# A change to a kernel

A Trainium2 kernel in raw Bass. Each change is traced through the code before it is run; then its result is given, and at the end why.

## The inputs

From the reference program:

~~~python
kernel_name = 'mk_xattn_ffn_d2_seqx_r8_58e187'
~~~

The reference program's inputs, by name, type and shape:

~~~text
x: float32 [32, 64, 256]
ctx_1024: float32 [32, 64, 128]
L0_xattn_Wq: float32 [256, 256]
L0_xattn_bq: float32 [256]
L0_xattn_Wk: float32 [128, 256]
L0_xattn_bk: float32 [256]
L0_xattn_Wv: float32 [128, 256]
L0_xattn_bv: float32 [256]
L0_xattn_Wkv_dca: float32 [128, 512]
L0_xattn_bkv_dca: float32 [512]
L0_xattn_qn_w: float32 [16]
L0_xattn_qn_b: float32 [16]
L0_xattn_kn_w: float32 [16]
L0_xattn_kn_b: float32 [16]
L0_xattn_kn_dca_w: float32 [16]
L0_xattn_kn_dca_b: float32 [16]
L0_xattn_Wo: float32 [256, 256]
L0_xattn_bo: float32 [256]
L0_ffn_gate_w: float32 [256, 768]
L0_ffn_up_w: float32 [256, 768]
L0_ffn_down_w: float32 [768, 256]
L0_ffn_gate_scale: float32 [768]
L0_ffn_up_scale: float32 [768]
L0_ffn_down_scale: float32 [256]
L1_xattn_Wq: float32 [256, 2048]
L1_xattn_Wk: float32 [128, 2048]
L1_xattn_Wv: float32 [128, 2048]
L1_xattn_Wo: float32 [2048, 256]
L1_xattn_gq: float32 [128]
L1_xattn_gk: float32 [128]
L1_ffn_w_gating: float32 [2, 256, 1024]
L1_ffn_w_linear: float32 [1024, 256]
~~~

## The kernel

This version passes the check below. Parts that the changes do not touch are left out, as marked.

~~~python
from contextlib import ExitStack
import numpy as np
import concourse.bass as bass
from concourse import mybir
F32 = mybir.dt.float32
F32R = mybir.dt.float32r
BF16 = mybir.dt.bfloat16
F8 = mybir.dt.float8e4
U32 = mybir.dt.uint32
U16 = mybir.dt.uint16
ALU = mybir.AluOpType
ACT = mybir.ActivationFunctionType
AX = mybir.AxisListType
P = 128
B, S, D, CD = 32, 64, 256, 128
ROWS = B * S
NT = ROWS // P
KD = D // P
PER = P // S
H = 16
LN_EPS = 1e-5
HD0 = D // H
DCA = 16
MAIN = S - DCA
QK_EPS = 1e-6
SCALE0 = HD0 ** -0.5
PAD = 32
GRP = P // PAD
PRM = 16
I0 = 768
J0 = I0 // P
GT = 4
GR = GT * P
NG = NT // GT
DH = 128
RMS_EPS = 1e-5
SCALE1 = DH ** 0.5
HC = 4
# ... lines 39 to 48 left out
W_CHUNK = 256
W0_CHUNKS = W0_COLS // W_CHUNK
W_PIECE = 1024
# ... lines 52 to 61 left out
def after(eng, sem, count):
    if isinstance(count, int) and count <= 0:
        return
    eng.wait_ge(sem, count)
# ... lines 66 to 75 left out
def live(i, n):
    return not isinstance(i, int) or 0 <= i < n
def build(nc, A, out):
# ... lines 79 to 83 left out
    with root:
        def sb(stack, name, shape, dt=F32):
            return stack.enter_context(nc.sbuf_tensor(name, shape, dt))
        def sem(name):
            return root.enter_context(nc.semaphore(name))
        banks = root.enter_context(nc.psum_tensor("banks", [P, 8 * 512], F32))
        bank = [banks[:, 512 * k:512 * (k + 1)] for k in range(8)]
        x_sb = sb(root, "x_sb", [P, NT, D])
        ident = sb(root, "ident", [P, P])
# ... lines 93 to 95 left out
        row_bn = sb(root, "row_bn", [P, NT, 6])
# ... lines 97 to 103 left out
        rnd = sb(root, "rnd", [P, 2, W_CHUNK])
# ... lines 105 to 115 left out
        w0_raw = sb(sr, "w0_raw", [P, W0_COLS])
# ... lines 117 to 123 left out
        w0 = sb(s0, "w0", [P, W0_COLS], F32R)
# ... lines 125 to 131 left out
        bo_bc = sb(sa, "bo_bc", [P, D])
        bqk = sb(sa, "bqk", [P, 2, D])
# ... lines 134 to 136 left out
        ssum = sb(sa, "ssum", [P, 2, H])
        cols = sb(sa, "cols", [P, KD, PRM])
        a_room = sb(sa, "a_room", [P, 64])
        a_xhat = sb(sa, "a_xhat", [P, 2, D])
        a_ctx = sb(sa, "a_ctx", [P, 2, CD])
# ... lines 142 to 145 left out
        prm = sb(sa, "prm", [P, D])
        b_room = sb(sa, "b_room", [P, 128])
        a_cT = sb(sa, "a_cT", [P, 2, 2, PER, S])
        qk_cent = sb(sa, "qk_cent", [P, 2, 2 * H, HD0])
# ... lines 150 to 152 left out
        kT0s = sb(sa, "kT0s", [P, KD * PER, 2, S])
        v_blk = sb(sa, "v_blk", [P, 2, PER, H // 2, 2 * HD0])
        prob = sb(sa, "prob", [P, 2, H, S])
        sinv = sb(sa, "sinv", [P, 2, 2, H])
        probT = sb(sa, "probT", [P, H // 2, P])
        oT = sb(sa, "oT", [P, KD, P])
        wo0 = sb(sa, "wo0", [P, KD, D])
# ... lines 160 to 187 left out
        f_xhat = sb(sf, "f_xhat", [P, GT, D])
# ... lines 189 to 222 left out
        wo_in, prm_in, bo_in, cols_done, cols_ready = sem("wo_in"), sem("prm_in"), sem("bo_in"), sem("cols_done"), sem("cols_ready")
        bv_ready, bo_done, bo_ready, row_negated, warm = sem("bv_ready"), sem("bo_done"), sem("bo_ready"), sem("row_negated"), sem("warm")
# ... lines 225 to 228 left out
        ctx_in = [sem("ctx_in0"), sem("ctx_in1")]
        xhat_ready = sem("xhat_ready")
        xT_done, xT_ready = sem("xT_done"), sem("xT_ready")
        qk_done, v_done = sem("qk_done"), sem("v_done")
        ln_steps = sem("ln_steps")
        sq_ready = sem("sq_ready")
        newton = sem("newton")
        scaled = sem("scaled")
        t_done, t_evac = sem("t_done"), sem("t_evac")
        v_ready = sem("v_ready")
        exp_ready, inv_ready, prob_ready = sem("exp_ready"), sem("inv_ready"), sem("prob_ready")
        pt_done, pt_evac = sem("pt_done"), sem("pt_evac")
        o_done, o_evac, y_done = sem("o_done"), sem("o_evac"), sem("y_done")
        x_biased, x_updated = sem("x_biased"), sem("x_updated")
        stored = sem("stored")
        cent_ready, sum_ready, max_ready, shifted = sem("cent_ready"), sem("sum_ready"), sem("max_ready"), sem("shifted")
        row_steps = sem("row_steps")
        s_group, centred = sem("s_group"), sem("centred")
        w0_in, sc_in = sem("w0_in"), sem("sc_in")
        magic_steps, w0_steps = sem("magic_steps"), sem("w0_steps")
        w1_hi_ready, w1_lo_ready = sem("w1_hi_ready"), sem("w1_lo_ready")
        f_xhat_ready, fT_done, fT_hi, fT_lo = sem("f_xhat_ready"), sem("fT_done"), sem("fT_hi"), sem("fT_lo")
        gate_done, up_done, down_done = sem("gate_done"), sem("up_done"), sem("down_done")
# ... lines 252 to 277 left out
            sem(n) for n in ("gate_b_ready", "gelu_ready", "up_b_ready", "hid_b_ready", "hid8_ready")]
        h_steps = sem("h_steps")
        d_rounded_y, d_updated = sem("d_rounded_y"), sem("d_updated")
        k_bank = (bank[1], bank[7])
        def ctx_bank(p):
            return bank[6 if p == 0 else 1][:, 2 * P:4 * P]
        def head_weights(eng, i):
            if i < TS:
                eng.wait_ge(w1_lo_ready, (KD * H * DH + (i + 1) * HC * DH) // W_CHUNK)
# ... lines 287 to 293 stand in the diff
        def newton_steps(pool, base, y, half, tmp):
            for n in range(0, NEWT_N, 4):
                if n:
                    pool.wait_ge(newton, base + n)
                pool.tensor_tensor(tmp, y, y, ALU.mult).then_inc(newton, 1)
                pool.wait_ge(newton, base + n + 1)
                pool.tensor_tensor(tmp, tmp, half, ALU.mult).then_inc(newton, 1)
                pool.wait_ge(newton, base + n + 2)
                pool.tensor_tensor(tmp, three_half[:, :].to_broadcast(tmp.shape), tmp, ALU.subtract).then_inc(newton, 1)
                pool.wait_ge(newton, base + n + 3)
                pool.tensor_tensor(y, y, tmp, ALU.mult).then_inc(newton, 1)
        def first_guess(dve, base, half, total, y, tmp):
            dve.tensor_scalar(half, total, 0.5 / HD0, 0.5 * QK_EPS, ALU.mult, ALU.add).then_inc(ln_steps, 1)
            dve.wait_ge(ln_steps, base + 1)
            dve.tensor_scalar(y.bitcast(U32), half.bitcast(U32), 1, None, ALU.logical_shift_right).then_inc(ln_steps, 1)
            dve.wait_ge(ln_steps, base + 2)
            dve.tensor_scalar(y.bitcast(U32), y.bitcast(U32), -1.0, RSQRT_MAGIC_HALF, ALU.mult, ALU.add).then_inc(ln_steps, 1)
# ... lines 311 to 313 left out
            dve.scalar_tensor_tensor(tmp, tmp, -1.0, half, ALU.mult, ALU.mult).then_inc(ln_steps, 1)
            dve.wait_ge(ln_steps, base + 5)
            dve.scalar_tensor_tensor(y, tmp, 1.5, y, ALU.add, ALU.mult).then_inc(ln_steps, 1)
        def weights_in(eng, g, j):
            u, chunks = J0 * g + j, W_PIECE // W_CHUNK
            if u % chunks == 0:
                eng.wait_ge(piece_in[u // chunks], 16)
# ... lines 321 to 324 left out
        def moments(dve, phase, t0, n):
            for t in range(t0, t0 + n):
                dve.wait_ge(row_steps, NT * phase + t + 1)
                dve.bn_aggr(row_stats[:, t, :], row_bn[:, t, :]).then_inc(row_aggr, 1)
        def roots(pool, phase, t0):
# ... lines 330 to 332 left out
            pool.tensor_tensor(row_v[:, :], row_stats[:, tiles, 1], row_eps[:, :].to_broadcast([P, GT]), ALU.add).then_inc(row_added, 1)
# ... lines 334 to 340 left out
        def key_bias(eng, b):
            main, dca = slice(b * S, b * S + MAIN), slice(b * S + MAIN, (b + 1) * S)
            for half, name in enumerate(("L0_xattn_bk", "L0_xattn_bv")):
                both = A[name].rearrange("(h two d) -> two h d", two=2, d=HD0)
                heads = slice(half * H // 2, (half + 1) * H // 2)
                eng.dma_start(bqk[main, 1, :].rearrange("p (h d) -> p h d", d=HD0)[:, heads, :], both[0].partition_broadcast(MAIN)).then_inc(bias_in, 16)
            eng.dma_start(bqk[dca, 1, :], A["L0_xattn_bkv_dca"][0:D].partition_broadcast(DCA)).then_inc(bias_in, 16)
        def parameter_rows(eng):
            for n, name in enumerate(("w", "b")):
                eng.dma_start(prm[n:n + 1, 0:P].rearrange("p (h d) -> p h d", d=HD0),
                              A["L0_xattn_qn_" + name].partition_broadcast(P // HD0).unsqueeze(0)).then_inc(prm_in, 16)
                for seg, kind in enumerate(("kn_", "kn_dca_")):
                    for odd in range(2):
                        r = key_row(seg, odd) + n
                        eng.dma_start(prm[r:r + 1, 0:P].rearrange("p (g two d) -> p two g d", two=2, d=HD0)[:, odd],
                                      A["L0_xattn_" + kind + name].partition_broadcast(GRP).unsqueeze(0)).then_inc(prm_in, 16)
# ... lines 357 to 361 left out
        BIAS_DMAS, PRM_DMAS, BV_ROW = 1 + 3 * PER, 2 + 8 + 3, 10
        def key_row(seg, odd):
            return 2 + 4 * seg + 2 * odd
        @block.sync
        def _(sp):
# ... lines 367 to 391 left out
            for piece in range(W_PIECES):
                cols = slice(piece * W_PIECE, (piece + 1) * W_PIECE)
                half = slice(piece % 2 * W_PIECE, (piece % 2 + 1) * W_PIECE)
# ... lines 395 to 403 left out
            def load_k(p):
                after(sp, z_done, TS * (p - 1))
                keys = ctx_rows[p * 2 * P:(p + 1) * 2 * P, :].rearrange("(a b r) d -> r a b d", a=2, b=PER)
                for half in range(2):
                    sp.dma_start(k_ctx[half * S:(half + 1) * S, p % 2, :, :, :], keys).then_inc(k_ctx_in[p % 2], 16)
            gu = [A["L1_ffn_w_gating"][s][k * P:(k + 1) * P, :] for k in range(KD) for s in range(2)]
            down = A["L1_ffn_w_linear"].rearrange("(j p) n -> j p n", p=P)
            def load_w2(c):
                per = I1 // W_CHUNK
                part = gu[c // per][:, c % per * W_CHUNK:(c % per + 1) * W_CHUNK] if c < 2 * KD * per else down[c - 2 * KD * per]
                after(sp, w2_ready, c - 1)
                sp.dma_start(w2_raw[:, c % 2, :], part).then_inc(w2_in[c % 2], 16)
# ... lines 416 to 419 left out
            sp.wait_ge(fT_done, NT // 2)
# ... lines 421 to 434 left out
            for g in range(NG):
                rows = slice(GT * g, GT * (g + 1))
                sp.wait_ge(d_updated, GT * (g + 1))
                sp.dma_start(out_dram[:, rows, :], x_sb[:, rows, :]).then_inc(stored, 16)
            sp.wait_ge(stored, NG * 16)
        @block.gpsimd
        def _(pool):
            pool.memset(prm[0:PRM, :], 0.0).then_inc(zeros, 1)
            pool.memset(ident[:, :], 0.0).then_inc(consts, 1)
# ... lines 444 to 449 left out
            pool.affine_select(out=ident[:, :], in_=ident[:, :], compare_op=ALU.not_equal, fill=1.0,
                               base=0, pattern=[[-1, P]], channel_multiplier=1).then_inc(consts, 1)
            pool.memset(a_cT[:], 0.0).then_inc(zeros, 1)
            pool.memset(v_blk[:], 0.0).then_inc(zeros, 1)
            roots(pool, 0, 0)
            def rounded(c):
                part = slice(c * W_CHUNK, (c + 1) * W_CHUNK)
                pool.wait_ge(w0_steps, 2 * c + 1)
                pool.tensor_tensor(w0[:, part], w0_raw[:, part], rnd[:, c % 2, :], ALU.subtract).then_inc(w0_steps, 1)
            def step(i, k):
                t = i + 1
                if live(t, NT):
                    pool.wait_ge(ln_steps, LN_N * (t + 1))
                    newton_steps(pool, NEWT_N * t, qk_rstd[:, t % 2, :], qk_half[:, t % 2, :], qk_tmp[:, t % 2, :])
                    pool.wait_ge(newton, NEWT_N * (t + 1))
# ... lines 465 to 489 stand in the diff
                    roots(pool, 1, i - 7)
            run_steps(A_FIRST, A_LAST, step)
            roots(pool, 1, NT - GT)
            def step(g, j, par):
                u = J0 * g + j
                cols = bass.ds(u * W_CHUNK, W_CHUNK)
                if j == 4 and g > 0:
                    roots(pool, 2, GT * (g - 1))
                weights_in(pool, g, j)
                pool.wait_ge(w1_hi_ready, u + 1)
                pool.tensor_tensor(w1_lo[:, cols], w1_raw[:, cols], w1_hi[:, cols].bitcast(F32), ALU.subtract).then_inc(w1_lo_ready, 1)
                pool.wait_ge(hid_hi_ready, u + 1)
                after(pool, down_done, u - 1)
                pool.tensor_tensor(hid_lo[:, par, :], hid[:, par, :], hid_hi[:, par, :].bitcast(F32), ALU.subtract).then_inc(hid_lo_ready, 1)
            run_groups(J0, step)
            def step(i, p, s):
                par = i % 2
                u = i - 3
                if live(u, NU):
                    pool.wait_ge(p_shifted, u + 1)
                    pool.wait_ge(root1, u + 2)
                    pool.tensor_tensor(pr[:, 1 - par, :, :], pr[:, 1 - par, :, :],
                                       rstd1[:, par, HC:2 * HC].unsqueeze(2).to_broadcast([P, HC, S]), ALU.mult).then_inc(p_scaled, 1)
                c, odd = divmod(i - 1 - W2_FIRST, 2)
                if 0 <= c < W2_CHUNKS:
                    cols = slice(c * W_CHUNK, (c + 1) * W_CHUNK)
                    if not odd:
                        pool.wait_ge(w2_magic, 2 * (c + 1))
                        pool.tensor_tensor(w2_raw[:, c % 2, :], w2_raw[:, c % 2, :], rnd[:, c % 2, :], ALU.add).then_inc(w2_added, 1)
                    else:
                        pool.wait_ge(w2_added, c + 1)
                        pool.tensor_tensor(w2[:, cols], w2_raw[:, c % 2, :], rnd[:, c % 2, :], ALU.subtract).then_inc(w2_ready, 1)
                if live(u, NU):
                    pool.wait_ge(pinv_ready, u + 1)
                    after(pool, pT_done, u - 1)
                    pool.tensor_tensor(p_n[:, 1 - par, :, :], pr[:, 1 - par, :, :],
                                       pinv[:, 1 - par, :].unsqueeze(2).to_broadcast([P, HC, S]), ALU.mult).then_inc(p_ready, 1)
                if live(i, NU + 1):
# ... lines 528 to 530 left out
                    pool.tensor_tensor(var1[:, :], sums[:, par, :], head_eps[:, :].to_broadcast([P, 2 * HC]), ALU.add).then_inc(var_ready, 1)
# ... lines 532 to 538 left out
            def normal8(t):
                after(pool, dT_done, (t - GT) // 2 + 1)
                pool.wait_ge(row_ready, rooted(3, t))
                pool.tensor_scalar(d_xhat[:, t % GT, :], x_sb[:, t, :], row_stats[:, t, 0:1], row_rstd[:, t, :],
                                   ALU.subtract, ALU.mult).then_inc(d_xhat_ready, 1)
# ... lines 544 to 549 left out
        def _(dve):
            dve.memset(qk_tmp[:, :, :], 0.0).then_inc(warm, 1)
            def centre(base, views, sums):
                n = len(views)
                for view, total in zip(views, sums):
                    dve.tensor_reduce(total, view, AX.X, ALU.add).then_inc(centred, 1)
                dve.wait_ge(centred, base + n)
                dve.tensor_scalar(qk_mean[:, :], qk_mean[:, :], 1.0 / HD0, None, ALU.mult).then_inc(centred, 1)
                if n > 1:
                    dve.tensor_scalar(qk_half[:, 0, :], qk_half[:, 0, :], 1.0 / HD0, None, ALU.mult).then_inc(centred, 1)
                dve.wait_ge(centred, base + n + (2 if n > 1 else 1))
                for view, total in zip(views, sums):
                    dve.tensor_tensor(view, view, total.unsqueeze(2).to_broadcast(view.shape), ALU.subtract).then_inc(centred, 1)
# ... lines 563 to 568 left out
            for t in range(GT):
                dve.bn_stats(row_bn[:, t, :], x_sb[:, t, :]).then_inc(row_steps, 1)
# ... lines 571 to 573 left out
            centre(3 * 2 + 2, [bqk[:, :, :].rearrange("p s (h d) -> p (s h) d", d=HD0)], [qk_mean[:, :]])
            dve.wait_ge(centred, 3 * 2 + 2 + 3)
            def normal(t, to, done, turned):
                phase = 1 if to is f_xhat else 2
                dve.wait_ge(row_ready, rooted(phase, t))
                after(dve, turned, (t - GT) // 2 + 1)
                dve.tensor_scalar(to[:, t % GT, :], x_sb[:, t, :], row_stats[:, t, 0:1], row_rstd[:, t, :],
                                  ALU.subtract, ALU.mult).then_inc(done, 1)
            def lo_of(n, source, hi, done):
                dve.wait_ge(hi, n + 1)
                cols = slice(2 * n * P, 2 * (n + 1) * P)
                dve.tensor_tensor(xT_lo[:, :, cols].rearrange("p k (a n) -> p a k n", a=2), source[:, :].rearrange("p (a k n) -> p a k n", a=2, k=KD),
                                  xT_hi[:, :, cols].bitcast(F32).rearrange("p k (a n) -> p a k n", a=2), ALU.subtract).then_inc(done, 1)
            def step(i, k):
                t = i + 1
                if live(t, NT):
                    dve.wait_ge(sq_ready, t + 1)
                    after(dve, scaled, t - 1)
                    dve.tensor_reduce(qk_mean[:, :], qk_sq[:, :, :], AX.X, ALU.add).then_inc(ln_steps, 1)
                    dve.wait_ge(ln_steps, LN_N * t + 1)
                    first_guess(dve, LN_N * t + 1, qk_half[:, t % 2, :], qk_mean[:, :], qk_rstd[:, t % 2, :], qk_tmp[:, t % 2, :])
                t = i
                both = banks[:, 5 * 512:7 * 512].rearrange("p (h s) -> p h s", s=S)
                if live(t, NT):
                    dve.wait_ge(s_group, GRP * (t + 1))
                    after(dve, shifted, 2 * t)
                    for seg, (lo, hi) in enumerate(((0, MAIN), (MAIN, S))):
                        dve.tensor_reduce(smax[:, seg, :], both[:, :, lo:hi], AX.X, ALU.max).then_inc(max_ready, 1)
                    dve.wait_ge(max_ready, 2 * (t + 1))
                    after(dve, pt_done, t - 1)
# ... lines 604 to 632 stand in the diff
                                      cols[:, :, BV_ROW + 1:BV_ROW + 2].to_broadcast([P, KD, P]), ALU.add).then_inc(bv_ready, 1)
                if -1 <= i < NG - 2:
                    dve.wait_ge(x_in, 16)
# ... lines 636 to 649 stand in the diff
                    for n in range(2):
                        lo_of(n, bank[n], fT_hi, fT_lo)
            run_steps(A_FIRST, A_LAST, step)
            dve.wait_ge(sc_in, 3 * 16)
            dve.memset(sums[:, :, :], 1.0).then_inc(sums_set, 1)
            dve.wait_ge(sums_set, 1)
            def ctx_lo(p, pp):
                dve.wait_ge(cT_hi, p + 1)
                dve.tensor_tensor(c_cT_lo[:, pp, :, :], ctx_bank(p).rearrange("p (a n) -> p a n", a=2),
                                  c_cT_hi[:, pp, :, :].bitcast(F32), ALU.subtract).then_inc(cT_lo, 1)
            def step(g, j, par):
# ... lines 661 to 666 left out
                if j == 0 and g < NG - 1:
                    for r in range(GT):
                        normal(GT * (g + 1) + r, f_xhat, f_xhat_ready, fT_done)
# ... lines 670 to 695 left out
            def group_output(g):
                for b in range(2):
                    rows = x_sb[:, GT * g + 2 * b:GT * g + 2 * b + 2, :]
                    dve.wait_ge(f_scaled, 2 * g + b + 1)
                    dve.tensor_tensor(rows, y_tmp[:, 2 * b:2 * b + 2, :], rows, ALU.add).then_inc(f_updated, 1)
            def group_stats(g):
                for b in range(2):
                    dve.wait_ge(f_updated, 2 * g + b + 1)
                    for r in range(2):
                        t = GT * g + 2 * b + r
                        dve.bn_stats(row_bn[:, t, :], x_sb[:, t, :]).then_inc(row_steps, 1)
            run_groups(J0, step)
            def fold_lo(n):
                dve.wait_ge(m_hi_ready, n + 1)
                dve.tensor_tensor(m_lo[:, 2 * n:2 * n + 2, :].rearrange("p h n -> p (h n)"), bank[4 + n % 2][:, :],
                                  m_hi[:, 2 * n:2 * n + 2, :].bitcast(F32).rearrange("p h n -> p (h n)"), ALU.subtract).then_inc(m_lo_ready, 1)
            def late_rows(k):
                dve.wait_ge(late_hi, k + 1)
                cols = slice((NT - GT + k) * P, (NT - GT + k + 1) * P)
                dve.tensor_tensor(xT_lo[:, :, cols], bank[1][:, 2 * P:4 * P].rearrange("p (k n) -> p k n", k=KD),
                                  xT_hi[:, :, cols].bitcast(F32), ALU.subtract).then_inc(late_lo, 1)
            def step(i, p, s):
# ... lines 718 to 742 left out
                c, odd = divmod(i - W2_FIRST, 2)
# ... lines 744 to 779 left out
            def normal8(t):
                dve.wait_ge(row_ready, rooted(3, t))
                dve.tensor_scalar(d_xhat[:, t % GT, :], x_sb[:, t, :], row_stats[:, t, 0:1], row_rstd[:, t, :],
                                  ALU.subtract, ALU.mult).then_inc(d_xhat_ready, 1)
            def output(p):
                dve.wait_ge(out_done, NS * (p + 1))
                tiles = bass.ds(2 * p, 2)
                dve.tensor_tensor(x_sb[:, tiles, :], bank[6][:, :].rearrange("p (a n) -> p a n", a=2), x_sb[:, tiles, :], ALU.add).then_inc(c_updated, 1)
                dve.wait_ge(c_updated, p + 1)
                for a in range(2):
                    dve.bn_stats(row_bn[:, 2 * p + a, :], x_sb[:, 2 * p + a, :]).then_inc(row_steps, 1)
# ... lines 791 to 800 left out
            def hidden8(u, par):
# ... lines 802 to 809 left out
                dve.tensor_tensor(h_sum[:, :], hid_b[:, par, :], h_magic_b[:, :], ALU.add).then_inc(h_steps, 1)
                dve.wait_ge(h_steps, 3 * u + 3)
                after(dve, d_down_done, u - 1)
                dve.tensor_tensor(hid8[:, par, :], h_sum[:, :], h_magic_b[:, :], ALU.subtract).then_inc(hid8_ready, 1)
            def group_output8(g):
                for b in range(2):
                    rows = x_sb[:, GT * g + 2 * b:GT * g + 2 * b + 2, :]
                    dve.wait_ge(d_rounded_y, 2 * g + b + 1)
                    dve.tensor_tensor(rows, y_b[:, b, :, :], rows, ALU.add).then_inc(d_updated, 2)
# ... lines 819 to 822 left out
        def _(act):
            act.dma_start(bqk[:, 0, :], A["L0_xattn_bq"].partition_broadcast(P)).then_inc(bias_in, 16)
# ... lines 825 to 828 left out
            parameter_rows(act)
            act.dma_start(bo_bc[:, :], A["L0_xattn_bo"].partition_broadcast(P)).then_inc(bo_in, 16)
            def normalised(t):
                after(act, xT_done, t - 1)
                act.wait_ge(row_negated, 2 * rooted(0, t))
                act.activation(a_xhat[:, t % 2, :], x_sb[:, t, :], ACT.Identity, scale=row_rstd[:, t, :], bias=row_neg[:, t, :]).then_inc(xhat_ready, 1)
            normalised(0)
            act.wait_ge(zeros, 3)
            def hi_of(n, source, turned, done):
# ... lines 838 to 850 stand in the diff
                    after(act, v_done, t - 1)
                    act.activation(a_xT[:, t % 2, :, :], bank[0][:, 0:D].rearrange("p (k n) -> p k n", k=KD), ACT.Copy).then_inc(xT_ready, 1)
# ... lines 853 to 863 stand in the diff
                    after(act, o_done, t - 1)
# ... lines 865 to 879 stand in the diff
                        act.wait_ge(cols_done, 1)
                        act.activation(cols[:, :, :].rearrange("p k r -> p (k r)"), bank[4][:, 0:KD * PRM], ACT.Copy).then_inc(cols_ready, 1)
                        act.wait_ge(cols_ready, 1)
                    act.wait_ge(t_done, t + 1)
# ... lines 884 to 900 stand in the diff
                after(act, down_done, u - 1)
                act.activation(hid_hi[:, par, :], hid[:, par, :], ACT.Copy).then_inc(hid_hi_ready, 1)
            def ctx_hi(p, pp):
                act.wait_ge(cT_done, p + 1)
                act.activation(c_cT_hi[:, pp, :, :].rearrange("p a n -> p (a n)"), ctx_bank(p), ACT.Copy).then_inc(cT_hi, 1)
            def step(g, j, par):
                u = J0 * g + j
                act.wait_ge(gate_done, u + 1)
                after(act, hid_ready, u - 1)
                act.activation(silu[:, par, :], bank[par][:, :], ACT.Silu, scale=gate_sc[:, j:j + 1]).then_inc(silu_ready, 1)
                if live(u - 1, NG * J0):
                    hidden_hi(u - 1, 1 - par)
                if j in (2, 3) and g < NG - 1:
                    hi_of(2 * (g + 1) + j - 2, bank[6 + j % 2], fT_done, fT_hi)
# ... lines 915 to 920 left out
                cols = bass.ds(u * W_CHUNK, W_CHUNK)
                act.activation(w1_hi[:, cols], w1_raw[:, cols], ACT.Copy).then_inc(w1_hi_ready, 1)
            run_groups(J0, step)
            hidden_hi(NG * J0 - 1, 1)
            def turned_weights(n):
                act.wait_ge(wvT_done, n + 1)
                after(act, m_done, 2 * n - 2)
                act.activation(wvT[:, n % 2, :, :].rearrange("p h n -> p (h n)"), bank[6 if n else 7][:, :], ACT.Copy).then_inc(wvT_ready, 1)
            def fold_hi(n):
                act.wait_ge(m_done, n + 1)
                act.activation(m_hi[:, 2 * n:2 * n + 2, :].rearrange("p h n -> p (h n)"), bank[4 + n % 2][:, :], ACT.Copy).then_inc(m_hi_ready, 1)
            def late_rows(k):
                act.wait_ge(late_T, k + 1)
                cols = slice((NT - GT + k) * P, (NT - GT + k + 1) * P)
                act.activation(xT_hi[:, :, cols], bank[1][:, 2 * P:4 * P].rearrange("p (k n) -> p k n", k=KD), ACT.Copy).then_inc(late_hi, 1)
            act.wait_ge(g_ready, 1)
            def step(i, p, s):
                par = i % 2
                w = i - 5
                if live(w, NU):
                    act.wait_ge(z_done, w // 2 + 1)
                    after(act, out_done, w - 1)
                    act.activation(z_hi[:, w % 2, :, :].rearrange("p c n -> p (c n)"), bank[4 + w % 2][:, :], ACT.Copy).then_inc(z_hi_ready, 1)
                u = i - 3
                if live(u, NU):
                    act.wait_ge(p_scaled, u + 1)
                    act.activation(pr[:, 1 - par, :, :], pr[:, 1 - par, :, :], ACT.Exp, scale=SCALE1).then_inc(p_exp, 1)
                if live(i, NU):
# ... lines 949 to 953 left out
                    act.activation(q_rows[:, :, :].rearrange("p h n -> p (h n)"), bank[0][:, :], ACT.Copy).then_inc(q_copied, 1)
# ... lines 955 to 1001 left out
            def turned8_evac(n, source):
                act.wait_ge(dT_done, n + 1)
                cols = slice(2 * n * P, 2 * (n + 1) * P)
                act.activation(xT8[:, :, cols].rearrange("p k (a n) -> p a k n", a=2), source[:, :].rearrange("p (a k n) -> p a k n", a=2, k=KD),
                               ACT.Copy, saturate=False).then_inc(dT_ready, 1)
            def gate8_copy(u):
                act.wait_ge(d_gate_done, u + 1)
                after(act, gelu_ready, u - 1)
                act.activation(gate_b[:, u % 2, :], bank[2 - 2 * (u % 2)][:, :], ACT.Copy).then_inc(gate_b_ready, 1)
            def up8_copy(u):
                act.wait_ge(d_up_done, u + 1)
                after(act, hid_b_ready, u - 1)
                act.activation(up_b[:, u % 2, :], bank[3 - 2 * (u % 2)][:, :], ACT.Copy).then_inc(up_b_ready, 1)
# ... lines 1015 to 1019 left out
            def rounded_output(g):
                act.wait_ge(d_down_done, J1 * (g + 1))
                for b in range(2):
                    after(act, d_updated, GT * (g - 1) + 2 * (b + 1))
                    act.activation(y_b[:, b, :, :].rearrange("p r n -> p (r n)"), bank[4 + b][:, :], ACT.Copy).then_inc(d_rounded_y, 1)
# ... lines 1025 to 1043 left out
        def key_weights(seg):
            if seg:
                return wraw[:, 2 * D:3 * D].rearrange("p (h d) -> p h d", d=HD0)
            return wraw[:, 0:2 * D].rearrange("p (h two d) -> p two h d", two=2, d=HD0)[:, 0]
        def value_weights(seg, odd):
            if seg:
                return wraw[:, 3 * D:4 * D].rearrange("p (r par d) -> p par r d", par=2, d=HD0)[:, odd]
            return wraw[:, 0:2 * D].rearrange("p (r par two d) -> p par two r d", par=2, two=2, d=HD0)[:, odd, 1]
        @block.tensor
        def _(pe):
            pe.wait_ge(consts, 7)
            def turned(n, to, source, ready, done, free):
                pe.wait_ge(ready, 2 * n + 2)
                if free is not None:
                    pe.wait_ge(*free)
                for a in range(2):
                    for kk in range(KD):
                        last = nc.tensor.transpose(to[:, (a * KD + kk) * P:(a * KD + kk + 1) * P], source[:, (2 * n + a) % GT, kk * P:(kk + 1) * P], ident[:, :])
                last.then_inc(done, 1)
            def step(i, k):
                t = i - 1
                if live(t, NT):
                    pe.wait_ge(prob_ready, 2 * (t + 1))
                    pe.wait_ge(t_evac, 5 * min(t + 2, NT))
                    for hp in range(H // 2):
                        last = nc.tensor.transpose(bank[3 + hp // 4][:, (hp % 4) * P:(hp % 4 + 1) * P],
                                                   prob[:, t % 2, 2 * hp:2 * hp + 2, :].rearrange("p h s -> p (h s)"), ident[:, :])
# ... lines 1071 to 1099 stand in the diff
                    after(pe, cent_ready, t)
                    for kk in range(KD):
                        nc.tensor.matmul(bank[1][:, 0:D], a_xT[:, t % 2, kk, :], wraw[:, 4 * D + kk * D:4 * D + (kk + 1) * D], start=kk == 0, stop=kk == KD - 1)
                    for seg in range(2):
# ... lines 1104 to 1126 stand in the diff
                    after(pe, pt_evac, 2 * (t - 1))
                    for s in range(2):
                        for c in range(KD):
# ... lines 1130 to 1140 stand in the diff
                    after(pe, shifted, 2 * t)
                    for g in (0, 2, 1, 3):
                        rows = slice(g * PAD, (g + 1) * PAD)
                        if g % 2:
                            pe.wait_ge(s_group, GRP * t + 1 + g // 2)
                        for c in range(KD):
                            for b in range(PER):
                                q = slice(b * S, (b + 1) * S)
                                place = (g % 2 * KD + c) * P
                                last = nc.tensor.matmul(bank[5 + g // 2][q, place:place + P], qT0[rows, c, q],
                                                        kT0s[rows, PER * c + b, :, :].rearrange("p two s -> p (two s)"), start=True, stop=True)
                        last.then_inc(s_group, 1)
            run_steps(A_FIRST, A_LAST, step)
            pe.wait_ge(w0_steps, 2 * (KD * 2 * I0 // W_CHUNK))
            def down(g, j, par):
                u = J0 * g + j
                pe.wait_ge(hid_lo_ready, u + 1)
                if j == 0:
                    after(pe, f_scaled, 2 * g)
                if u == 0:
                    pe.wait_ge(w0_steps, 2 * W0_CHUNKS)
                for r in range(GT):
                    for n, part in enumerate((hid_hi, hid_lo)):
                        last = nc.tensor.matmul(bank[4 + r // 2][:, (r % 2) * D:(r % 2 + 1) * D],
                                                part[:, par, r * P:(r + 1) * P], w0_down[:, j, :],
                                                start=j == 0 and n == 0 and r % 2 == 0,
                                                stop=j == J0 - 1 and n == 1, skip_group_check=True)
                last.then_inc(down_done, 1)
            def ctx_T(p, pp):
                pe.wait_ge(c_ctx_in[pp], 8 * (p - pp) + 16)
                for a in range(2):
                    last = nc.tensor.transpose(ctx_bank(p)[:, a * P:(a + 1) * P], c_ctx[:, pp, a, :], ident[:, :])
                last.then_inc(cT_done, 1)
            def step(g, j, par):
# ... lines 1175 to 1178 left out
                for s, (done, free) in enumerate(((gate_done, silu_ready), (up_done, hid_ready))):
                    after(pe, free, u - 1)
                    for kk in range(KD):
                        w = w0_gu[:, kk, s, j * P:(j + 1) * P]
                        nc.tensor.matmul(bank[2 * s + par][:, :], w, xT_hi[:, kk, rows], start=kk == 0, stop=False)
                        last = nc.tensor.matmul(bank[2 * s + par][:, :], w, xT_lo[:, kk, rows], start=False, stop=kk == KD - 1)
# ... lines 1185 to 1189 left out
                if j in (2, 3) and g < NG - 1:
                    free = (cxT_lo, 2 * (g - 2) + j - 1) if g > 1 else (fT_lo, 2 * g + j - 1) if g > 0 else (x_updated, NT)
                    turned(2 * (g + 1) + j - 2, bank[6 + j % 2], f_xhat, f_xhat_ready, fT_done, free)
# ... lines 1193 to 1250 left out
            def step(i, p, s):
                par = i % 2
                a, g = divmod(s, TS)
                cols = slice(g * HC * DH, (g + 1) * HC * DH)
# ... lines 1255 to 1279 left out
                if live(w, NU):
                    k, odd = divmod(w, 2)
# ... lines 1282 to 1353 left out
                k, odd = divmod(i - 4, 2)
# ... lines 1355 to 1416 left out
~~~

## The check

Each version is built for the chip and then run in the instruction-level simulator with its race detector on. The run must end, and the outputs must be finite and agree with the reference within bounds. A version can fail by a data race, a semaphore race, a deadlock, NaN or inf, wrong values, a read of memory that it has not written, or a refusal by the build. The simulator fills memory that was never written with NaN and refuses most reads of bytes that still belong to an earlier tile.

## Change 1, to the kernel above

~~~diff
--- before.py
+++ after.py
@@ -287,7 +287,7 @@
         def pT_bank(i):
             return k_bank[1 - i % 2] if i <= NU else k_bank[1]
         block = root.enter_context(nc.Block())
-        A_FIRST, A_LAST = -2, NT + 1
+        A_FIRST, A_LAST = -3, NT + 2
         LN_N, NEWT_N = 7, 8
         def chunks(i):
             return [i] if 0 <= i < NT - 1 else [NT - 1, NT] if i == NT - 1 else [W0_CHUNKS - 1] if i == NT else []
@@ -465,25 +465,24 @@
                     after(pool, t_done, t)
                     pool.tensor_tensor(qk_norm[:, :, :], qk_cent[:, t % 2, :, :],
                                        qk_rstd[:, t % 2, :].unsqueeze(2).to_broadcast([P, 2 * H, HD0]), ALU.mult).then_inc(scaled, 1)
-                for c in chunks(i):
+                for c in chunks(i - 1):
                     pool.wait_ge(magic_steps, 2 * c + 2)
                     part = slice(c * W_CHUNK, (c + 1) * W_CHUNK)
                     pool.tensor_tensor(w0_raw[:, part], w0_raw[:, part], rnd[:, c % 2, :], ALU.add).then_inc(w0_steps, 1)
-                    if c != chunks(i)[-1]:
-                        rounded(c)
+                    pool.wait_ge(w0_steps, 2 * c + 1)
+                    pool.tensor_tensor(w0[:, part], w0_raw[:, part], rnd[:, c % 2, :], ALU.subtract).then_inc(w0_steps, 1)
+                t = i - 1
+                if live(t, NT):
+                    if t == 0:
+                        pool.wait_ge(bo_ready, 1)
+                    pool.wait_ge(xhat_ready, t + 1)
+                    pool.tensor_tensor(x_sb[:, t, :], x_sb[:, t, :], bo_bc[:, :], ALU.add).then_inc(x_biased, 1)
                 t = i
                 if live(t, NT):
                     pool.wait_ge(inv_ready, t + 1)
                     for seg, (lo, hi) in enumerate(((0, MAIN), (MAIN, S))):
                         pool.tensor_tensor(prob[:, t % 2, :, lo:hi], prob[:, t % 2, :, lo:hi],
                                            sinv[:, t % 2, seg, :].unsqueeze(2).to_broadcast([P, H, hi - lo]), ALU.mult).then_inc(prob_ready, 1)
-                for c in chunks(i)[-1:]:
-                    rounded(c)
-                if live(t, NT):
-                    if t == 0:
-                        pool.wait_ge(bo_ready, 1)
-                    pool.wait_ge(xhat_ready, t + 1)
-                    pool.tensor_tensor(x_sb[:, t, :], x_sb[:, t, :], bo_bc[:, :], ALU.add).then_inc(x_biased, 1)
                 if -1 <= i < NG - 2:
                     roots(pool, 0, GT * (i + 2))
                 if i in (7, 11, 15):
@@ -604,29 +603,40 @@
                     for seg, (lo, hi) in enumerate(((0, MAIN), (MAIN, S))):
                         dve.tensor_tensor(prob[:, t % 2, :, lo:hi], both[:, :, lo:hi],
                                           smax[:, seg, :].unsqueeze(2).to_broadcast([P, H, hi - lo]), ALU.subtract).then_inc(shifted, 1)
+                t = i - 2
+                if live(t, NT):
+                    dve.wait_ge(y_done, t + 1)
+                    dve.wait_ge(x_biased, t + 1)
+                    dve.tensor_tensor(x_sb[:, t, :], bank[2][:, 0:D], x_sb[:, t, :], ALU.add).then_inc(x_updated, 1)
+                    dve.wait_ge(x_updated, t + 1)
+                    dve.bn_stats(row_bn[:, t, :], x_sb[:, t, :]).then_inc(row_steps, 1)
+                    moments(dve, 1, t, 1)
+                if i == 0:
+                    dve.wait_ge(bo_done, 1)
+                    dve.wait_ge(bo_in, 16)
+                    dve.tensor_tensor(bo_bc[:, :], bank[4][:, 0:D], bo_bc[:, :], ALU.add).then_inc(bo_ready, 1)
+                t = i
+                if live(t, NT):
+                    dve.wait_ge(exp_ready, t + 1)
+                    dve.tensor_reduce(ssum[:, 0, :], prob[:, t % 2, :, 0:MAIN], AX.X, ALU.add).then_inc(sum_ready, 1)
+                    dve.tensor_reduce(ssum[:, 1, :], prob[:, t % 2, :, MAIN:S], AX.X, ALU.add).then_inc(sum_ready, 1)
+                t = i + 2
+                if live(t, NT):
+                    dve.wait_ge(qk_done, t + 1)
+                    after(dve, scaled, t - 1)
+                    after(dve, sq_ready, t - 1)
+                    dve.tensor_tensor(qk_cent[:, t % 2, :, :].rearrange("p h d -> p (h d)"), bank[1][:, :],
+                                      bqk[:, :, :].rearrange("p s n -> p (s n)"), ALU.add).then_inc(cent_ready, 1)
+                t = i
+                if live(t, NT):
+                    dve.wait_ge(sum_ready, 2 * t + 2)
+                    after(dve, prob_ready, 2 * (t - 1))
+                    dve.reciprocal(sinv[:, t % 2, :, :], ssum[:, :, :]).then_inc(inv_ready, 1)
                 for c in chunks(i):
                     if c == 0:
                         dve.wait_ge(w0_in, 3 * 16)
                     after(dve, w0_steps, 2 * (c - 1))
                     e4m3_magic(dve, magic_steps, 2 * c, w0_raw[:, c * W_CHUNK:(c + 1) * W_CHUNK], rnd[:, c % 2, :])
-                if i == 0:
-                    dve.wait_ge(bo_done, 1)
-                    dve.wait_ge(bo_in, 16)
-                    dve.tensor_tensor(bo_bc[:, :], bank[4][:, 0:D], bo_bc[:, :], ALU.add).then_inc(bo_ready, 1)
-                if live(t, NT):
-                    dve.wait_ge(exp_ready, t + 1)
-                    dve.tensor_reduce(ssum[:, 0, :], prob[:, t % 2, :, 0:MAIN], AX.X, ALU.add).then_inc(sum_ready, 1)
-                    dve.tensor_reduce(ssum[:, 1, :], prob[:, t % 2, :, MAIN:S], AX.X, ALU.add).then_inc(sum_ready, 1)
-                    dve.wait_ge(sum_ready, 2 * t + 2)
-                    after(dve, prob_ready, 2 * (t - 1))
-                    dve.reciprocal(sinv[:, t % 2, :, :], ssum[:, :, :]).then_inc(inv_ready, 1)
-                t = i + 2
-                if live(t, NT):
-                    dve.wait_ge(qk_done, t + 1)
-                    after(dve, scaled, t - 1)
-                    after(dve, sq_ready, t - 1)
-                    dve.tensor_tensor(qk_cent[:, t % 2, :, :].rearrange("p h d -> p (h d)"), bank[1][:, :],
-                                      bqk[:, :, :].rearrange("p s n -> p (s n)"), ALU.add).then_inc(cent_ready, 1)
                 if i == -1:
                     dve.wait_ge(cols_ready, 1)
                     dve.tensor_tensor(bvT[:, :, :], cols[:, :, BV_ROW:BV_ROW + 1].to_broadcast([P, KD, P]),
@@ -636,14 +646,6 @@
                     for r in range(GT * (i + 2), GT * (i + 3)):
                         dve.bn_stats(row_bn[:, r, :], x_sb[:, r, :]).then_inc(row_steps, 1)
                     moments(dve, 0, GT * (i + 2), GT)
-                t = i - 1
-                if live(t, NT):
-                    dve.wait_ge(y_done, t + 1)
-                    dve.wait_ge(x_biased, t + 1)
-                    dve.tensor_tensor(x_sb[:, t, :], bank[7][:, D:2 * D], x_sb[:, t, :], ALU.add).then_inc(x_updated, 1)
-                    dve.wait_ge(x_updated, t + 1)
-                    dve.bn_stats(row_bn[:, t, :], x_sb[:, t, :]).then_inc(row_steps, 1)
-                    moments(dve, 1, t, 1)
                 if i == NT - 1:
                     for r in range(GT):
                         normal(r, f_xhat, f_xhat_ready, fT_done)
@@ -838,13 +840,14 @@
                 act.wait_ge(turned, n + 1)
                 cols = slice(2 * n * P, 2 * (n + 1) * P)
                 act.activation(xT_hi[:, :, cols].rearrange("p k (a n) -> p a k n", a=2), source[:, :].rearrange("p (a k n) -> p a k n", a=2, k=KD), ACT.Copy).then_inc(done, 1)
+            def turned_keys(t, seg):
+                keys = bank[3][:, D:2 * D].rearrange("p (e s) -> p e s", s=S)
+                lo, hi = ((0, MAIN), (MAIN, S))[seg]
+                for odd in range(2):
+                    r = key_row(seg, odd)
+                    act.activation(kT0s[:, :, odd, lo:hi], keys[:, :, lo:hi], ACT.Identity,
+                                   scale=cols[:, 0, r:r + 1], bias=cols[:, 0, r + 1:r + 2]).then_inc(t_evac, 1)
             def step(i, k):
-                t = i - 1
-                if live(t, NT):
-                    act.wait_ge(pt_done, t + 1)
-                    after(act, o_done, t)
-                    for half in range(2):
-                        act.activation(probT[:, 4 * half:4 * half + 4, :].rearrange("p c n -> p (c n)"), bank[3 + half][:, :], ACT.Copy).then_inc(pt_evac, 1)
                 t = i + 2
                 if live(t, NT):
                     act.wait_ge(xT_done, t + 1)
@@ -853,11 +856,6 @@
                     keys = bank[0][:, D:D + P].rearrange("p (b s) -> p b s", b=PER)
                     for seg, (lo, hi) in enumerate(((0, MAIN), (MAIN, S))):
                         act.activation(a_cT[:, t % 2, seg, :, lo:hi], keys[:, :, lo:hi], ACT.Copy).then_inc(xT_ready, 1)
-                t = i - 1
-                if live(t, NT):
-                    act.wait_ge(o_done, t + 1)
-                    after(act, y_done, t)
-                    act.activation(oT[:, :, :].rearrange("p k n -> p (k n)"), bank[7][:, 0:D], ACT.Copy).then_inc(o_evac, 1)
                 t = i
                 if live(t, NT):
                     act.wait_ge(v_done, t + 1)
@@ -865,15 +863,27 @@
                     for odd in range(2):
                         keys = slice(odd * S, (odd + 1) * S)
                         act.activation(v_blk[keys, t % 2, :, :, odd * HD0:(odd + 1) * HD0],
-                                       bank[2][keys, 0:D].rearrange("p (b r d) -> p b r d", b=PER, d=HD0), ACT.Copy).then_inc(v_ready, 1)
+                                       bank[7][keys, 0:D].rearrange("p (b r d) -> p b r d", b=PER, d=HD0), ACT.Copy).then_inc(v_ready, 1)
+                if live(i + 3, NT) and i + 3:
+                    normalised(i + 3)
+                t = i - 1
+                if live(t, NT):
+                    act.wait_ge(pt_done, t + 1)
+                    after(act, o_done, t)
+                    for half in range(2):
+                        act.activation(probT[:, 4 * half:4 * half + 4, :].rearrange("p c n -> p (c n)"), bank[3 + half][:, :], ACT.Copy).then_inc(pt_evac, 1)
                 if i == NT:
                     for n in range(2):
                         hi_of(n, bank[n], fT_done, fT_hi)
+                t = i
                 if live(t, NT):
                     act.wait_ge(shifted, 2 * (t + 1))
                     act.activation(prob[:, t % 2, :, :], prob[:, t % 2, :, :], ACT.Exp, scale=SCALE0).then_inc(exp_ready, 1)
-                if live(i + 3, NT):
-                    normalised(i + 3)
+                t = i - 1
+                if live(t, NT):
+                    act.wait_ge(o_done, t + 1)
+                    after(act, y_done, t)
+                    act.activation(oT[:, :, :].rearrange("p k n -> p (k n)"), bank[7][:, D:2 * D], ACT.Copy).then_inc(o_evac, 1)
                 t = i + 1
                 if live(t, NT):
                     if t == 0:
@@ -884,17 +894,15 @@
                     after(act, s_group, GRP * t)
                     act.activation(qT0[:, :, :].rearrange("p c n -> p (c n)"), bank[3][:, 0:D], ACT.Identity,
                                    scale=cols[:, 0, 0:1], bias=cols[:, 0, 1:2]).then_inc(t_evac, 1)
-                    keys = bank[3][:, D:2 * D].rearrange("p (e s) -> p e s", s=S)
-                    for seg, (lo, hi) in enumerate(((0, MAIN), (MAIN, S))):
-                        for odd in range(2):
-                            r = key_row(seg, odd)
-                            act.activation(kT0s[:, :, odd, lo:hi], keys[:, :, lo:hi], ACT.Identity,
-                                           scale=cols[:, 0, r:r + 1], bias=cols[:, 0, r + 1:r + 2]).then_inc(t_evac, 1)
+                    turned_keys(t, 0)
                 t = i + 2
                 if live(t, NT):
                     act.wait_ge(cent_ready, t + 1)
                     after(act, ln_steps, LN_N * (t - 1) + 1)
                     act.activation(qk_sq[:, :, :], qk_cent[:, t % 2, :, :], ACT.Square).then_inc(sq_ready, 1)
+                t = i + 1
+                if live(t, NT):
+                    turned_keys(t, 1)
             run_steps(A_FIRST, A_LAST, step)
             def hidden_hi(u, par):
                 act.wait_ge(hid_ready, u + 1)
@@ -1071,29 +1079,6 @@
                     last.then_inc(pt_done, 1)
                 t = i + 2
                 if live(t, NT):
-                    pe.wait_ge(xhat_ready, t + 1)
-                    pe.wait_ge(ctx_in[t % 2], 16 * (t // 2 + 1))
-                    after(pe, xT_ready, 3 * t)
-                    for kk in range(KD):
-                        nc.tensor.transpose(bank[0][:, kk * P:(kk + 1) * P], a_xhat[:, t % 2, kk * P:(kk + 1) * P], ident[:, :])
-                    nc.tensor.transpose(bank[0][:, D:D + P], a_ctx[:, t % 2, :], ident[:, :]).then_inc(xT_done, 1)
-                if i == NT:
-                    for n in range(2):
-                        turned(n, bank[n], f_xhat, f_xhat_ready, fT_done, None)
-                t = i - 1
-                if live(t, NT):
-                    pe.wait_ge(pt_evac, 2 * (t + 1))
-                    pe.wait_ge(v_ready, 2 * (t + 1))
-                    after(pe, x_updated, t)
-                    for kk in range(KD):
-                        for b in range(PER):
-                            q = slice(b * S, (b + 1) * S)
-                            for g in range(GRP):
-                                last = nc.tensor.matmul(bank[7][g * PAD:(g + 1) * PAD, kk * P + b * S:kk * P + (b + 1) * S],
-                                                        v_blk[:, t % 2, b, GRP * kk + g, :], probT[:, 2 * g + kk, q], start=True, stop=True)
-                    last.then_inc(o_done, 1)
-                t = i + 2
-                if live(t, NT):
                     if t == 0:
                         pe.wait_ge(centred, 3 * 2 + 2)
                     pe.wait_ge(xT_ready, 3 * (t + 1))
@@ -1104,23 +1089,39 @@
                         last = nc.tensor.matmul(bank[1][:, D:2 * D].rearrange("p (h d) -> p h d", d=HD0), a_cT[:, t % 2, seg].rearrange("p b s -> p (b s)"),
                                                 key_weights(seg), start=seg == 0, stop=seg == 1)
                     last.then_inc(qk_done, 1)
-                t = i - 1
-                if live(t, NT):
-                    pe.wait_ge(o_evac, t + 1)
-                    for kk in range(KD):
-                        last = nc.tensor.matmul(bank[7][:, D:2 * D], oT[:, kk, :], wo0[:, kk, :], start=kk == 0, stop=kk == KD - 1)
-                    last.then_inc(y_done, 1)
-                if i == -1:
-                    pe.wait_ge(prm_in, PRM_DMAS * 16)
-                    for kk in range(KD):
-                        last = nc.tensor.transpose(bank[4][:, kk * PRM:(kk + 1) * PRM], prm[0:PRM, kk * P:(kk + 1) * P], ident[0:PRM, 0:PRM])
-                    last.then_inc(cols_done, 1)
+                if i == NT:
+                    for n in range(2):
+                        turned(n, bank[n], f_xhat, f_xhat_ready, fT_done, None)
                 if i == 0:
                     pe.wait_ge(bv_ready, 1)
                     pe.wait_ge(wo_in, 16)
                     for kk in range(KD):
                         last = nc.tensor.matmul(bank[4][:, 0:D], bvT[:, kk, :], wo0[:, kk, :], start=kk == 0, stop=kk == KD - 1)
                     last.then_inc(bo_done, 1)
+                t = i - 1
+                if live(t, NT):
+                    pe.wait_ge(pt_evac, 2 * (t + 1))
+                    pe.wait_ge(v_ready, 2 * min(t + 2, NT))
+                    for kk in range(KD):
+                        for b in range(PER):
+                            q = slice(b * S, (b + 1) * S)
+                            for g in range(GRP):
+                                last = nc.tensor.matmul(bank[7][g * PAD:(g + 1) * PAD, D + kk * P + b * S:D + kk * P + (b + 1) * S],
+                                                        v_blk[:, t % 2, b, GRP * kk + g, :], probT[:, 2 * g + kk, q], start=True, stop=True)
+                    last.then_inc(o_done, 1)
+                t = i + 3
+                if live(t, NT):
+                    pe.wait_ge(xhat_ready, t + 1)
+                    pe.wait_ge(ctx_in[t % 2], 16 * (t // 2 + 1))
+                    after(pe, xT_ready, 3 * t)
+                    for kk in range(KD):
+                        nc.tensor.transpose(bank[0][:, kk * P:(kk + 1) * P], a_xhat[:, t % 2, kk * P:(kk + 1) * P], ident[:, :])
+                    nc.tensor.transpose(bank[0][:, D:D + P], a_ctx[:, t % 2, :], ident[:, :]).then_inc(xT_done, 1)
+                if i == -1:
+                    pe.wait_ge(prm_in, PRM_DMAS * 16)
+                    for kk in range(KD):
+                        last = nc.tensor.transpose(bank[4][:, kk * PRM:(kk + 1) * PRM], prm[0:PRM, kk * P:(kk + 1) * P], ident[0:PRM, 0:PRM])
+                    last.then_inc(cols_done, 1)
                 t = i + 1
                 if live(t, NT):
                     pe.wait_ge(scaled, t + 1)
@@ -1130,11 +1131,20 @@
                             last = nc.tensor.transpose(bank[3][:, s * D + c * P:s * D + (c + 1) * P],
                                                        qk_norm[:, s * H + c * H // 2:s * H + (c + 1) * H // 2, :].rearrange("p h d -> p (h d)"), ident[:, :])
                     last.then_inc(t_done, 1)
+                t = i - 1
+                if live(t, NT):
+                    pe.wait_ge(o_evac, t + 1)
+                    after(pe, x_updated, t)
+                    for kk in range(KD):
+                        last = nc.tensor.matmul(bank[2][:, 0:D], oT[:, kk, :], wo0[:, kk, :], start=kk == 0, stop=kk == KD - 1)
+                    last.then_inc(y_done, 1)
+                t = i + 1
+                if live(t, NT):
                     after(pe, v_ready, 2 * t)
                     for b in range(PER):
                         for seg in range(2):
                             for odd in range(2):
-                                last = nc.tensor.matmul(bank[2][odd * S:(odd + 1) * S, b * P:(b + 1) * P].rearrange("p (r d) -> p r d", d=HD0),
+                                last = nc.tensor.matmul(bank[7][odd * S:(odd + 1) * S, b * P:(b + 1) * P].rearrange("p (r d) -> p r d", d=HD0),
                                                         a_cT[:, t % 2, seg, b, :], value_weights(seg, odd), start=seg == 0, stop=seg == 1)
                     last.then_inc(v_done, 1)
                     pe.wait_ge(t_evac, 5 * (t + 1))
~~~

### Trace

1. Hunks in order.
- `A_FIRST, A_LAST` go from -2, NT+1 to -3, NT+2.
- Pool: `chunks(i)` becomes `chunks(i - 1)`, both halves together (`w0_steps`, `rnd`). The bias add moves to t=i-1 (`x_biased`).
- DVE: the x update moves from t=i-1, bank 7 [D:2D], to t=i-2, bank 2 [0:D]. `bo_bc`, sums, `qk_cent`, reciprocal and magic are reordered.
- ACT: `turned_keys` is split per segment. probT, oT, `normalised` and exp are reordered. v is read from bank 7 [0:D], o from bank 7 [D:2D].
- PE: the xT transpose goes to t=i+3. o goes to bank 7 [D:2D], y to bank 2, v to bank 7 [0:D]. The o wait becomes `2 * min(t + 2, NT)`, and `after(pe, x_updated, t)` moves from o to y.

2. Constants: ROWS=2048, NT=16, NG=4, KD=2, J0=6. `w0` has 3072+1536=4608 columns, so 18 chunks. `chunks` gives 0..14 one per step, [15,16] at i=15 and [17] at i=16. Pool therefore needs i=17 for chunk 17, and DVE needs i=17 for tile 15. With the last bound exclusive, A_LAST=18 supplies 17. The body of `run_steps` is left out, but the old bounds fit the same reading.

3. First trips. Does xT(0) start? At i=-3 PE takes t=0 and needs `xhat_ready` 1, given by `normalised(0)` before the loop; the guard `live(i + 3, NT) and i + 3` skips a second one. At i=-2 ACT evacuates xT(0), `xT_ready` reaches 3, PE issues qk(0), then xT(1) after `normalised(1)`. DVE makes `qk_cent` 0 and ACT its squares. At i=-1 DVE's first guess finds `sq_ready` 1. The start-up proceeds.

4. Middle trip i=5, looking for a cycle.
- PE pT(4) needs `prob_ready` 10 (Pool step 4) and `t_evac` 30, whose last increment is ACT's `turned_keys(5, 1)` in step 4.
- qk(7) needs `xT_ready` 24, ACT's first work in step 5.
- o(4) needs `pt_evac` 10 and `v_ready` 12; ACT evacuates v(5) before probT(4), from `v_done` 6 of PE step 4.
- xT(8) needs `xhat_ready` 9, from `normalised(8)` in ACT step 5.
- DVE x update 3 needs `y_done` 4 (PE step 4) and `x_biased` 4 (Pool step 4). Exp(5) needs only the shift. `qk_cent` 7 needs `scaled` 6, from Pool step 4.
- ACT's square 7 waits for that cent, then the second key segment runs, and PE scores wait `t_evac` 35. Every wait points to something earlier; no cycle.

5. Weight chunks. DVE chunk 5 waits `w0_steps` 8, so chunks 0..3, done by Pool step 4. DVE chunk 16 at step 15 waits 30, so chunks 0..14; Pool finishes 14 at step 15 before its wait on `inv_ready`. DVE chunk 17 at step 16 waits 32: Pool finishes chunk 15 in step 16. The `rnd` halves are not overwritten early.

6. Bank 7 now holds v and o. Can PE write o(t) while ACT reads v(t+1) in the same bank? `pe.wait_ge(v_ready, 2 * min(t + 2, NT))` closes that. Can v(i+1) be written while ACT reads o(i-1)? PE has waited `o_evac` t+1 for y just before v. o(t) follows o_evac(t-1) through the preceding step's y. Clearing of written-bits by `start` does no harm, since each side's accumulation is complete when the other begins.

7. Banks 0, 3 and 4. xT(i+3) waits `xT_ready` 3(i+3), so bank 0 was read. pT waits for all five key and query evacuations before rewriting bank 3. In bank 4, the bo product at i=0 is read by DVE before the sums and reciprocal of tile 0, on which `prob_ready` 2 and so pT(0) depend. These are ordered.

8. Bank 2 inside the loop. y(t) waits `after(pe, x_updated, t)`, so DVE has read y(t-1). The bias add of tile 0 runs at Pool step 1, after `bo_ready` from DVE step 0; the first x update is at step 2, and phase 0 row statistics are all issued by step 1, so `row_steps` counts keep order.

9. Last trips on DVE. At i=15 DVE updates tile 13, then runs `normal` 0..3 and, under the same `if i == NT - 1`, `lo_of` for both turned pairs. Those wait for PE and ACT step 16. PE reaches it: y(14) needs `x_updated` 14 (tiles 0..13), satisfied. In step 16 PE does pT(15) and `turned` into banks 0 and 1, ACT copies, and `fT_lo` reaches 2. No deadlock. Tile 14 is updated only at DVE step 16 and tile 15 at step 17, both after `fT_lo` is 2.

10. Who next writes bank 2? After the loop PE has `pe.wait_ge(w0_steps, 2 * (KD * 2 * I0 // W_CHUNK))`, which is 24: chunks 0..11, complete by Pool step 12. Then at u=0, par=0, the up product goes to `bank[2 * s + par]` with s=1: bank 2, all 512 columns, `start=kk == 0`. Its own guard `after(pe, free, u - 1)` has count -1, so no wait. DVE's reader is `dve.tensor_tensor(x_sb[:, t, :], bank[2][:, 0:D], ...)` for t=15 at step 17.

11. Is that pair ordered elsewhere? y(15) waited for `x_updated` 15, covering tile 14 only. `fT_lo` comes before that read on DVE, so it cannot cover it. The printed `(x_updated, NT)` wait stands in `turned` for j=2 and 3 at g=0, after j=0 has already written bank 2. It covers banks 6 and 7, where y used to be. Previously bank 2 held v, whose last evacuation PE awaited through `v_ready`; that protection no longer covers bank 2's reader. Lines 1175 to 1178 at the top of the step are left out; nothing printed shows an `x_updated` wait there, and a full wait there would make the j=2 one redundant.

12. Consequence. After y(15) PE has only the four gate matmuls into bank 0 before overwriting bank 2, while DVE may still have tile 14's statistics, chunk 17's magic and then the tile 15 read to do. The Trainium skill's PSUM page states that a TensorE write and a VectorE read of one bank and quadrant at once raise a collision, with nothing arbitrating. Here the same bytes are also at stake: [0:256] of y(15).

13. Remaining: `turned_keys` makes two plus two increments after the query's one, keeping five per tile. Operands keep legal engines; Pool touches no PSUM.

14. Weighing: the loop itself is ordered and does not deadlock. The fault is the boundary between attention and the first feed-forward group, where the up product at u=0 overwrites bank 2 with no printed wait for DVE's read of tile 15. The forecast is a data race there, subject only to the four unseen lines.

Verdict before the run: it fails with a data race (chance of passing: 17 in 100).

### Result

The version failed with a data race.

~~~text
PsumBankConflict: PSUM bank conflict (core 0): DVE READ(banks) and the earlier PE WRITE(banks) both use PSUM bank 2, partitions 0-31, and nothing orders them: the earlier instruction is PE instruction #996 and engine DVE is only synchronized with PE instructions through #988.
Prior Instruction I-8472 :  PE Matmult out=[dt.float32@banks_set+1024:[[4096, 128], [1, 512]]] in=[dt.float32r@xT_lo_set+2048:[[4096, 128], [1, 512]], dt.float32r@w0_set+2304:[[4608, 128], [1, 128]]] start_tensor_calc=False stop_tensor_calc=True tile_size=(128, 128) tile_position=(0, 0)  update:S[up_done]++1
Current Instruction I-2565 : DVE TensorTensor wait:S[x_biased]>=16 out=[dt.float32@x_sb_set+3840:[[4096, 128], [1, 256]]] in=[dt.float32@banks_set+1024:[[4096, 128], [1, 256]], dt.float32@x_sb_set+3840:[[4096, 128], [1, 256]]] op=AluOpType.add  update:S[x_updated]++1
~~~

## Trying a fix

Steps 10 to 12 found it: PE's write to `banks_set+1024` is bank 2's up product (`w0_set+2304` gives kk=1, s=1, j=0), and DVE's read pairs it with `x_sb_set+3840`, tile 15. Moving y to bank 2 requires `x_updated` 16 before that product; one post-loop PE wait supplies it.

~~~diff
--- before.py
+++ after.py
@@ -1162,4 +1162,5 @@
                         last.then_inc(s_group, 1)
             run_steps(A_FIRST, A_LAST, step)
+            pe.wait_ge(x_updated, NT)
             pe.wait_ge(w0_steps, 2 * (KD * 2 * I0 // W_CHUNK))
             def down(g, j, par):
~~~

The wait counts all 16 updates, so tile 15's read of bank 2 completes before any feed-forward product. The added risk is a deadlock, but DVE needs only `y_done` 16, `x_biased` 16, `fT_hi` 2 and chunk 17's `w0_steps` 32, all supplied without PE's post-loop work. Banks 0 and 1 keep their old guards, and bank 7 its later wait. A fault hidden behind this one, in left-out lines, is the remaining doubt. Chance of passing: 89 in 100.

The patched version passed the check.

The pass confirms that ordering tile 15's read first cures the fault; the patched version was not run on a chip. Holding the gate products too gives up their overlap with that read.

"DVE needs only" is false: `normal` also waits for `row_ready`, whose increments stand in left-out lines; the pass shows that they arrive. "Banks 0 and 1 keep their old guards" and the reading of `w0_set+2304` rest on left-out lines; the new wait itself follows `fT_lo` 2.

## Why change 1 failed

The deciding rule is in the message and in the Trainium skill's PSUM page: a TensorE write and a VectorE read of one bank and quadrant must be ordered.

Before the change y lay in bank 7, and the wait in `turned` came before that bank's next printed write. A run on a chip could give wrong results (not tried): the page describes a collision with wrong data, and y(15) could be overwritten before it is read.

The trace in hindsight. Step 10 decided it by asking who next writes bank 2, and step 11 by showing that no printed wait covers tile 15. Recounted and right: 24 for `w0_steps`, count -1 for the guard, and four gate matmuls before the first up matmul. Step 11's "covering tile 14 only" is loose: `x_updated` 15 covers tiles 0 to 14. So is its "banks 6 and 7, where y used to be": y was in bank 7 alone.

Step 2 read `run_steps` without its body; the failing read at tile 15 fits i=17. Steps 11 and 14 left open lines 1175 to 1178, and the first result settles that nothing there ordered tile 15's read before the up product. The absence of deadlock in steps 3 to 9 is supported by the pass of the patched version, whose loop is unchanged.

To carry over. When a change moves a matmul result to another PSUM bank, find that bank's next writer in the same quadrants, in the loop and after it, and check that some chain of waits orders the reader, the last trip's included, before it; the wait that guarded the old bank may come too late for the new one.
